# Rescheduling the one-time weight preparation and moving part of the early probability splitting from the vector engine to GpSimd

A Trainium2 kernel in raw Bass, reviewed for correctness before it was run.

## The reference

~~~python
import numpy as np
import jax
import jax.numpy as jnp
def _softmax(x, axis=-1):
    return jax.nn.softmax(x, axis=axis)
def _gelu(x):
    return jax.nn.gelu(x, approximate=True)
def _silu(x):
    return jax.nn.silu(x)
def _sigmoid(x):
    return jax.nn.sigmoid(x)
def _layernorm(x, axis=-1, eps=1e-05):
    m = jnp.mean(x, axis=axis, keepdims=True)
    v = jnp.var(x, axis=axis, keepdims=True)
    return (x - m) / jnp.sqrt(v + eps)
def _scatter_add(tgt, idx, src, axis=0):
    return tgt.at[idx].add(src)
def _segment_sum(src, seg, n):
    return jax.ops.segment_sum(src, seg, n)
kernel_name = 'mk_sandwich_d1_jaxref_r4_ea11cb'
def setup_inputs(seed: int=0):
    np.random.seed(seed)
    _w = jnp.asarray
    def _L0_attn_setup():
        import jax, jax.numpy as jnp
        import numpy as np
        D = 256
        K_LOW1 = D // 4
        K_LOW2 = D // 4
        def mix_precision_matmul(x, w):
            d = x.shape[-1]
            w1 = w[:K_LOW1]
            wh = w[K_LOW1:d - K_LOW2]
            w2 = w[d - K_LOW2:]
            y1 = jnp.matmul(x[..., :K_LOW1].astype(jnp.float16), w1.astype(jnp.float16)).astype(jnp.float32)
            yh = jnp.matmul(x[..., K_LOW1:d - K_LOW2], wh)
            y2 = jnp.matmul(x[..., d - K_LOW2:].astype(jnp.float16), w2.astype(jnp.float16)).astype(jnp.float32)
            return y1 + yh + y2
        key = jax.random.key(seed)
        k1, k2, k3, k4 = jax.random.split(key, 4)
        B, N, d = (8, 512, D)
        x = jax.random.normal(k1, (B, N, d), dtype=jnp.float32)
        weight_qkv = jax.random.normal(k2, (d, 3 * d), dtype=jnp.float32) * d ** (-0.5)
        out_w = jax.random.normal(k3, (d, d), dtype=jnp.float32) * d ** (-0.5)
        out_b = jax.random.normal(k4, (d,), dtype=jnp.float32) * 0.01
        return {'x': x, 'weight_qkv': weight_qkv, 'out_w': out_w, 'out_b': out_b}
    _L0_attn_in = _L0_attn_setup()
    def _L0_ffn_setup():
        import jax, jax.numpy as jnp
        import numpy as np
        DIM = 256
        def _reference_tuple_inner(x, W_r, W_k, W_v, mu_r, mu_k):
            B, T, C = x.shape
            x_prev = jnp.concatenate([jnp.zeros((B, 1, C), x.dtype), x[:, :-1, :]], axis=1)
            xr = mu_r * x + (1.0 - mu_r) * x_prev
            xk = mu_k * x + (1.0 - mu_k) * x_prev
            r = jax.nn.sigmoid(jnp.einsum('btc,dc->btd', xr, W_r))
            k = jnp.einsum('btc,dc->btd', xk, W_k)
            k_act = jnp.square(jax.nn.relu(k))
            out = r * jnp.einsum('btc,dc->btd', k_act, W_v)
            new_state = x[:, -1, :]
            return (out, new_state)
        key = jax.random.key(seed)
        ks = jax.random.split(key, 6)
        B, T, C = (8, 512, DIM)
        x = jax.random.normal(ks[0], (B, T, C), dtype=jnp.float32)
        s = 1.0 / np.sqrt(C)
        W_r = jax.random.uniform(ks[1], (C, C), jnp.float32, -s, s)
        W_k = jax.random.uniform(ks[2], (C, C), jnp.float32, -s, s)
        W_v = jax.random.uniform(ks[3], (C, C), jnp.float32, -s, s)
        mu_r = jax.random.uniform(ks[4], (C,), jnp.float32)
        mu_k = jax.random.uniform(ks[5], (C,), jnp.float32)
        return {'x': x, 'W_r': W_r, 'W_k': W_k, 'W_v': W_v, 'mu_r': mu_r, 'mu_k': mu_k}
    _L0_ffn_in = _L0_ffn_setup()
    _d = {'L0_attn_x': _L0_attn_in['x'], 'L0_attn_weight_qkv': _L0_attn_in['weight_qkv'], 'L0_attn_out_w': _L0_attn_in['out_w'], 'L0_attn_out_b': _L0_attn_in['out_b'], 'L0_ffn_W_r': _L0_ffn_in['W_r'], 'L0_ffn_W_k': _L0_ffn_in['W_k'], 'L0_ffn_W_v': _L0_ffn_in['W_v'], 'L0_ffn_mu_r': _L0_ffn_in['mu_r'], 'L0_ffn_mu_k': _L0_ffn_in['mu_k']}
    _x0 = _d['L0_attn_x']
    _d['L0_attn_x'] = jax.random.normal(jax.random.fold_in(jax.random.key(seed), 1), (4, 2048, 256), dtype=_x0.dtype)
    del _x0
    return _d
def reference(L0_attn_x, L0_attn_weight_qkv, L0_attn_out_w, L0_attn_out_b, L0_ffn_W_r, L0_ffn_W_k, L0_ffn_W_v, L0_ffn_mu_r, L0_ffn_mu_k):
    def _L0_attn_ref(x, weight_qkv, out_w, out_b):
        import jax, jax.numpy as jnp
        import numpy as np
        D = 256
        K_LOW1 = D // 4
        K_LOW2 = D // 4
        def mix_precision_matmul(x, w):
            d = x.shape[-1]
            w1 = w[:K_LOW1]
            wh = w[K_LOW1:d - K_LOW2]
            w2 = w[d - K_LOW2:]
            y1 = jnp.matmul(x[..., :K_LOW1].astype(jnp.float16), w1.astype(jnp.float16)).astype(jnp.float32)
            yh = jnp.matmul(x[..., K_LOW1:d - K_LOW2], wh)
            y2 = jnp.matmul(x[..., d - K_LOW2:].astype(jnp.float16), w2.astype(jnp.float16)).astype(jnp.float32)
            return y1 + yh + y2
        d = x.shape[-1]
        qkv = mix_precision_matmul(x, weight_qkv)
        q, k, v = jnp.split(qkv, 3, axis=-1)
        q = q / jnp.sqrt(jnp.asarray(d, dtype=q.dtype))
        qk = jnp.einsum('bqd,bkd->bqk', q, k)
        s = jax.nn.softmax(qk, axis=-1)
        y = jnp.einsum('bqk,bkd->bqd', s, v)
        return jnp.matmul(y, out_w.T) + out_b
    def _L0_ffn_ref(x, W_r, W_k, W_v, mu_r, mu_k):
        import jax, jax.numpy as jnp
        import numpy as np
        DIM = 256
        def _reference_tuple_inner(x, W_r, W_k, W_v, mu_r, mu_k):
            B, T, C = x.shape
            x_prev = jnp.concatenate([jnp.zeros((B, 1, C), x.dtype), x[:, :-1, :]], axis=1)
            xr = mu_r * x + (1.0 - mu_r) * x_prev
            xk = mu_k * x + (1.0 - mu_k) * x_prev
            r = jax.nn.sigmoid(jnp.einsum('btc,dc->btd', xr, W_r))
            k = jnp.einsum('btc,dc->btd', xk, W_k)
            k_act = jnp.square(jax.nn.relu(k))
            out = r * jnp.einsum('btc,dc->btd', k_act, W_v)
            new_state = x[:, -1, :]
            return (out, new_state)
        return _reference_tuple_inner(x, W_r, W_k, W_v, mu_r, mu_k)[0]
    x = L0_attn_x
    x = x + _layernorm(_L0_attn_ref(_layernorm(x, axis=-1), L0_attn_weight_qkv, L0_attn_out_w, L0_attn_out_b), axis=-1)
    x = x + _layernorm(_L0_ffn_ref(_layernorm(x, axis=-1), L0_ffn_W_r, L0_ffn_W_k, L0_ffn_W_v, L0_ffn_mu_r, L0_ffn_mu_k), axis=-1)
    return x
_drawn_inputs = setup_inputs
def setup_inputs(seed=0):
    import zlib
    import numpy as np
    out = dict(_drawn_inputs(seed))
    spreads = {}
    factors = {}
    for name, (base, spread) in spreads.items():
        noise = np.random.default_rng([zlib.crc32(name.encode()), seed]).standard_normal(out[name].shape)
        drawn = base * np.exp(spread * noise) if base else spread * noise
        out[name] = jnp.asarray(drawn.astype(out[name].dtype))
    for name, factor in factors.items():
        out[name] = (out[name] * factor).astype(out[name].dtype)
    return out
~~~

## The kernel before

This version passed the check below.

Parts that the change does not touch are left out, as marked.

~~~python
from contextlib import ExitStack
import concourse.bass as bass
from concourse import mybir
F32 = mybir.dt.float32
F32R = mybir.dt.float32r
F16 = mybir.dt.float16
ALU = mybir.AluOpType
ACT = mybir.ActivationFunctionType
AX = mybir.AxisListType
P = 128
BLK = 512
EPS = 1e-5
LN2 = 0.6931471805599453
def sandwich(nc, x, w_qkv, out_w, out_b, w_r, w_k, w_v, mu_r, mu_k, out):
    NB, N, D = x.shape
    LOW = D // 4
    HALVES = D // P
    NJ = N // BLK
    NT = BLK // P
    NC = N // BLK
    NKT = N // P
    RT = 2
    ROWS = RT * P
    UNITS = RT * NC
    PER = N // ROWS
    H = NB * PER
    STEPS = NKT // UNITS
    RING = 3
    assert D == 2 * P and N % BLK == 0 and NJ == 4 and NT == 4 and UNITS == 8 and PER == 2 * NJ
    X_EXP = 11
    A_EXP = 15
    Q_EXP = X_EXP + A_EXP - 11
    P_EXP = 15
    W_EXP = 15
    MIX_EXP = 11
    LEAST = 2.0 ** -20
    SCALE = float(D) ** -0.5
    EXP = (4, 8)
    HIGH = (10, 13)
    LOWER = (11, 14)
    FIRST_EXP = (7, 8)
    FIRST_HIGH = (7, 9)
    FIRST_LOWER = (10, 13)
    TURN_P = (15, 18)
    INVERT = 18
    VALUES = 23
    LOAD_RES = 25
    Y_HIGH = 31
    Y_LOW = 31
    PROJECT = 33
    ATTEND = 33
    ATT_RSQRT = 34
    ATT_NORM = 34
    RESIDUAL = 35
    RES_STATS = 36
    RES_RSQRT = 39
    MIX_IN = 39
    TURN = 41
    XT = 41
    DIFF = 41
    MIX = (44, 45)
    SPLIT = 47
    SPLIT_LOW = 47
    RECEPT = 50
    KEYS = 50
    RECEPT_OUT = 53
    SQUARE = 52
    SQUARE_LOW = 52
    FEED = 55
    GATE = 55
    GATE_STATS = 56
    GATE_RSQRT = 56
    GATE_NORM = 57
    FINISH = 58
    STORE = 63
    QUERY = -6
    Q_HIGH = -6
    Q_LOW = -3
    PREP, PREP_EVERY = 18, 12
    PREP_LOAD, PREP_STATS, PREP_RSQRT, PREP_NORM, PREP_HIGH, PREP_LOWER, PREP_TURN = -8, 0, 1, 2, 4, 6, 7
    FOLD_AT, WEIGHTS_AT, VAL_AT, PEAKS_AT, PEAKS_TURN_AT, DIAGONAL_AT, SPREAD_AT, TOPS_AT = 3, 5, 6, 8, 11, 12, 15, 16
    W_HIGH_AT, W_LOW_AT = (17, 19), (18, 20)
    SLOTS = UNITS * (H - 1) + STORE + 1
    DRAIN = H - 1
    xb = x.rearrange("b (j t p) d -> b j p t d", p=P, t=NT)
    xh = x.rearrange("b (j t p) d -> (b j) p t d", p=P, t=RT)
    oh = out.rearrange("b (j t p) d -> (b j) p t d", p=P, t=RT)
    ctx = ExitStack()
    with ctx:
        def sb(name, shape, dt=F32):
            return ctx.enter_context(nc.sbuf_tensor(name, shape, dt))
        def sem(name):
            return ctx.enter_context(nc.semaphore(name))
        def bank(name):
            return ctx.enter_context(nc.psum_tensor(name, [P, BLK], F32))
        ident = sb("ident", [P, P])
        twos = sb("twos", [P, P])
        OUT, KEY, REC, VAL = range(4)
# ... lines 99 to 108 left out
        PEAKS = 7
# ... lines 110 to 139 left out
        q_lo = sb("q_lo", [P, 2, HALVES, ROWS], F16)
        probs = sb("probs", [P, 2, RT, N])
        p_hi = sb("p_hi", [P, 2, N], F16)
        p_lo = sb("p_lo", [P, 2, N], F16)
        pt_hi = sb("pt_hi", [P, 2, NKT, ROWS], F16)
        pt_lo = sb("pt_lo", [P, 2, NKT, ROWS], F16)
# ... lines 146 to 183 left out
        S = [bank(f"S{i}") for i in range(RING)]
        Y = [bank(f"Y{i}") for i in range(2)]
        M = [bank(f"M{i}") for i in range(3)]
        QUERY_BANK = TURN_BANK = M[0]
        REC_BANK = FEED_BANK = M[1]
        KEY_BANK = OUT_BANK = M[2]
# ... lines 190 to 197 left out
        def at(k, offset):
            h, rest = divmod(k - offset, UNITS)
            return h if rest == 0 and 0 <= h < H else None
        def begun(k, offset):
            return min(max((k - offset) // UNITS + 1, 0), H)
        def exp_at(k, first, later):
            for t in range(RT):
                h = at(k, first[t])
                if h == 0:
                    return h, t
                h = at(k, later[t])
                if h is not None and h > 0:
                    return h, t
            return None
        def prep(k, offset):
# ... lines 213 to 216 left out
            return None
        qk_in = sem("qk_in"); vo_in = sem("vo_in"); w_in = sem("w_in"); vec_in = sem("vec_in")
        ident_zero = sem("ident_zero"); ident_made = sem("ident_made"); consts_made = sem("consts_made")
        w_half_made = sem("w_half_made"); w_rounded = sem("w_rounded"); w_turned = sem("w_turned")
# ... lines 221 to 224 left out
        val_kept = sem("val_kept"); row_norms = sem("row_norms"); peaks_made = sem("peaks_made")
        peaks_turned = sem("peaks_turned"); peak_kept = sem("peak_kept"); diag_made = sem("diag_made")
        peaks_spread = sem("peaks_spread"); top_made = sem("top_made"); mix_top_made = sem("mix_top_made")
        inv_top_made = sem("inv_top_made"); weight_scale_made = sem("weight_scale_made")
        row_square_made = sem("row_square_made"); inv_row_made = sem("inv_row_made"); parts_made = sem("parts_made")
        scales_made = sem("scales_made"); feed_part_made = sem("feed_part_made"); sum_inverted = sem("sum_inverted")
        w_hi_made = sem("w_hi_made"); w_lo_made = sem("w_lo_made")
        x_in = [sem(f"x_in{i}") for i in range(NJ)]
        pre_stats = sem("pre_stats"); pre_moments = sem("pre_moments"); pre_eps = sem("pre_eps")
        pre_rstd = sem("pre_rstd"); pre_normed = sem("pre_normed")
        plane_hi_made = sem("plane_hi_made"); plane_lo_made = sem("plane_lo_made")
        xt_in = [sem(f"xt_in{i}") for i in range(NC)]
        q_done = sem("q_done"); q_hi_made = sem("q_hi_made"); q_lo_made = sem("q_lo_made")
        s_done = sem("s_done"); s_copied = sem("s_copied"); max_made = sem("max_made"); bias_made = sem("bias_made")
        exp_made = sem("exp_made"); p_hi_made = sem("p_hi_made"); p_lo_made = sem("p_lo_made")
        pt_in = [sem(f"pt_in{i}") for i in range(RT)]
        pv_done = sem("pv_done"); y_hi_made = sem("y_hi_made"); y_lo_made = sem("y_lo_made")
        inv_made = sem("inv_made"); o_done = sem("o_done"); att_made = sem("att_made")
        res_in = [sem(f"res_in{i}") for i in range(2)]
        stored = [sem(f"stored{i}") for i in range(2)]
        a_stats = sem("a_stats"); a_moments = sem("a_moments"); a_eps_added = sem("a_eps_added")
        a_mean_turned = sem("a_mean_turned"); a_rstd_made = sem("a_rstd_made"); a_shift_made = sem("a_shift_made")
        att_normed = sem("att_normed"); res_made = sem("res_made")
        r_stats = sem("r_stats"); r_moments = sem("r_moments"); r_eps_added = sem("r_eps_added")
        r_rstd_made = sem("r_rstd_made"); mix_in_made = sem("mix_in_made")
        mix_in_turned = sem("mix_in_turned"); xt_made = sem("xt_made"); carried = sem("carried")
        diff_made = sem("diff_made"); mixed_made = sem("mixed_made"); xm_hi_made = sem("xm_hi_made")
        xm_lo_made = sem("xm_lo_made")
        key_done = sem("key_done"); relu_made = sem("relu_made"); sq_made = sem("sq_made"); sq_hi_made = sem("sq_hi_made")
# ... lines 254 to 265 left out
        QK_COLS, V_COLS = slice(0, 2 * D), slice(2 * D, 3 * D)
        STAGED = (out_w, w_k, w_r, w_v)
        QK_BANK, FOLD_BANK, PEAK_BANK, PEAKS_BANK = Y[1], M[2], M[0], Y[0]
        TURN_BANKS = [S[0], S[1], Y[0], M[1], M[1], Y[1], Y[0]]
        first = [xs[:, 0], xs[:, 1], gate.rearrange("p i t d -> p (i t) d"), att.rearrange("p i t d -> p (i t) d")]
        WEIGHTS = ((REC, TURN_BANKS[5]), (OUT, FOLD_BANK), (KEY, TURN_BANKS[4]), (VAL, relu))
# ... lines 272 to 275 left out
        def _(sp):
            def load_x(n):
                b, i = divmod(n, NJ)
                to, done = rows_of(n), x_in[n % NJ]
                sp.dma_start(to[:, :, 0:LOW], xb[b, i, :, :, D - LOW:D]).then_inc(done, 16)
                sp.dma_start(to[:, :, LOW:2 * LOW], xb[b, i, :, :, 0:LOW]).then_inc(done, 16)
                sp.dma_start(to[:, :, 2 * LOW:D], xb[b, i, :, :, LOW:D - LOW]).then_inc(done, 16)
            def reload_x(n):
                sp.wait_ge(plane_lo_made, NJ if n < NJ + 2 else n - 1)
                load_x(n)
            def load_qkv(cols, done):
                sp.dma_start(stage_qkv[0][0:LOW, cols], w_qkv[D - LOW:D, cols]).then_inc(done, 16)
                sp.dma_start(stage_qkv[0][LOW:P, cols], w_qkv[0:LOW, cols]).then_inc(done, 16)
                sp.dma_start(stage_qkv[1][:, cols], w_qkv[LOW:D - LOW, cols]).then_inc(done, 16)
            def turn_planes(n):
                b, i = divmod(n, NJ)
                kts = slice(i * NT, (i + 1) * NT)
                if b >= 2 and i == 0:
                    sp.wait_ge(s_done, (b - 1) * PER * UNITS)
                sp.wait_ge(plane_lo_made, n + 1)
                sp.dma_start_transpose(turned[:, b % 2, kts].rearrange("p k l t -> p (k l) t"),
                                       planes[:, b % 2, kts].rearrange("p k l d -> p (k l d)")).then_inc(xt_in[i], 16)
            def turn_probs(h, t):
                a, cols = h % 2, slice(t * P, (t + 1) * P)
                if h == 1 and t == 0:
                    sp.wait_ge(w_turned, 7)
                if h >= 2 and t == 0:
                    sp.wait_ge(pv_done, h - 1)
                sp.wait_ge(p_hi_made, h * RT + t + 1)
                sp.dma_start_transpose(pt_hi[:, a, :, cols], p_hi[:, t, :]).then_inc(pt_in[t], 16)
                sp.wait_ge(p_lo_made, h * RT + t + 1)
                sp.dma_start_transpose(pt_lo[:, a, :, cols], p_lo[:, t, :]).then_inc(pt_in[t], 16)
            def load_residual(h):
                if h >= 2:
                    sp.wait_ge(res_made, (h - 1) * RT)
                sp.dma_start(x_res[:, h % 2], xh[h]).then_inc(res_in[h % 2], 16)
            def store(h):
                sp.wait_ge(out_made, (h + 1) * RT)
                sp.dma_start(oh[h], gate[:, h % 2]).then_inc(stored[h % 2], 16)
            def load_weight(i):
                sp.dma_start(stage_w[:, i], STAGED[i].rearrange("(h p) c -> p h c", p=P)).then_inc(vo_in if i == 0 else w_in, 16)
            load_qkv(QK_COLS, qk_in)
            for n in range(NJ):
                load_x(n)
            load_qkv(V_COLS, vo_in)
# ... lines 321 to 327 left out
            turn_planes(3)
            sp.dma_start(bias_row[:, :], out_b.rearrange("(a n) -> a n", a=1).broadcast_to([P, D])).then_inc(vec_in, 16)
            for i, m in enumerate((mu_r, mu_k)):
                for h in range(HALVES):
                    sp.dma_start(mu[:, i, h:h + 1], m[h * P:(h + 1) * P].rearrange("(p a) -> p a", a=1)).then_inc(vec_in, 16)
            for k in range(SLOTS):
                for t in range(RT):
# ... lines 335 to 344 left out
            for i in range(2):
                sp.wait_ge(stored[i], H // 2 * 16)
        @block.gpsimd
        def _(pool):
# ... lines 349 to 393 left out
            def att_rsqrt(h):
                pool.wait_ge(a_moments, (h + 1) * RT)
                pool.tensor_tensor(avar[:, :], amv[:, :, 1], eps[:, :], ALU.add).then_inc(a_eps_added, 1)
                if h < DRAIN:
                    pool.tensor_tensor(aminus[:, :], zeros[:, :], amv[:, :, 0], ALU.subtract).then_inc(a_mean_turned, 1)
                pool.wait_ge(a_eps_added, h + 1)
                pool.tensor_tensor(arstd[:, :], avar[:, :], minus_half[:, 0:RT], ALU.pow).then_inc(a_rstd_made, 1)
# ... lines 401 to 409 left out
            def gate_rsqrt(h):
# ... lines 411 to 414 left out
                if h < DRAIN:
                    pool.tensor_tensor(gminus[:, :], zeros[:, :], gmv[:, :, 0], ALU.subtract).then_inc(g_mean_turned, 1)
                pool.wait_ge(g_eps_added, h + 1)
                pool.tensor_tensor(grstd[:, :], gvar[:, :], minus_half[:, 0:RT], ALU.pow).then_inc(g_rstd_made, 1)
# ... lines 419 to 430 left out
            def differences(h):
                pool.wait_ge(xt_made, h + 1)
                pool.wait_ge(carried, h + 1)
                pool.tensor_tensor(diff[:, :, :], xt[:, h % 2, :, 1:ROWS + 1], xt[:, h % 2, :, 0:ROWS],
                                   ALU.subtract).then_inc(diff_made, 1)
            def carry(h):
                if h + 1 == H:
# ... lines 438 to 444 left out
            def split_low(h):
                for i in range(2):
                    pool.wait_ge(xm_hi_made, h * 2 + i + 1)
                    pool.tensor_tensor(xm_lo[:, i], mixed[:, i], xm_hi[:, i], ALU.subtract).then_inc(xm_lo_made, 1)
            def squares_low(h):
                pool.wait_ge(sq_made, h + 1)
                pool.wait_ge(sq_hi_made, h + 1)
                pool.tensor_tensor(sq_lo[:, :, :], square[:, :, :], sq_hi[:, :, :], ALU.subtract).then_inc(sq_lo_made, 1)
            def finish(h):
                for t in range(RT):
                    pool.wait_ge(g_normed, h * RT + t + 1)
                    pool.tensor_tensor(gate[:, h % 2, t, :], gate[:, h % 2, t, :], res[:, h % 4, t, :],
                                       ALU.add).then_inc(out_made, 1)
            def planes_low(n):
                pool.wait_ge(plane_hi_made, n + 1)
                pool.tensor_tensor(planes[:, 0, n * NT:(n + 1) * NT, 2, :], rows_of(n)[:, :, P:D],
                                   planes[:, 0, n * NT:(n + 1) * NT, 1, :], ALU.subtract).then_inc(plane_lo_made, 1)
            pre_rsqrt(0)
            pre_rsqrt(1)
            pre_rsqrt(2)
            planes_low(1)
            pre_rsqrt(3)
            planes_low(2)
            planes_low(3)
            for k in range(SLOTS):
                if k == TOPS_AT + 1:
                    scales()
                if (h := at(k, SQUARE_LOW)) is not None and h < DRAIN:
                    squares_low(h)
                if (h := at(k, GATE_RSQRT)) is not None:
                    gate_rsqrt(h)
                if (h := at(k, ATT_RSQRT)) is not None:
                    att_rsqrt(h)
                if (h := at(k, RES_RSQRT)) is not None:
                    res_rsqrt(h)
                if (h := at(k, RESIDUAL)) is not None and h < DRAIN:
                    add_attention(h)
                if (h := at(k, DIFF)) is not None:
                    if h < DRAIN:
                        differences(h)
                    carry(h)
                if (h := at(k, SPLIT_LOW)) is not None and h < DRAIN:
                    split_low(h)
                if (n := prep(k, PREP_RSQRT)) is not None:
                    pre_rsqrt(n)
                if (h := at(k, FINISH)) is not None and h < DRAIN:
                    finish(h)
        @block.scalar
        def _(act):
# ... lines 494 to 503 left out
            def row_norms_of():
                act.wait_ge(w_in, (len(STAGED) - 1) * 16)
                for e in range(HALVES):
                    act.activation(square[:, e, :], stage_w[:, KEY, e], ACT.Square,
                                   accum_out=peaks[:, ROW_0 + e:ROW_0 + e + 1]).then_inc(row_norms, 1)
            def keep_val():
                act.wait_ge(w_turned, 7)
                copy(relu[:, :, :], pair(TURN_BANKS[6][:, :])).then_inc(val_kept, 1)
            def weight_high(i):
                w, from_ = WEIGHTS[i]
                act.wait_ge(weight_scale_made, 1)
                act.activation(wt_hi[:, w], folded(from_), ACT.Identity,
# ... lines 516 to 519 left out
            def planes_high(n):
                b, i = divmod(n, NJ)
                if b >= 2 and i == 0:
                    act.wait_ge(pv_done, (b - 1) * PER)
                act.wait_ge(pre_normed, (n + 1) * NT)
# ... lines 525 to 531 left out
            def exponents(h, t):
                act.wait_ge(bias_made, h * RT + t + 1)
                if t == 0 and h >= 4:
                    act.wait_ge(att_made, (h - 3) * RT)
                act.activation(probs[:, h % 2, t, :], probs[:, h % 2, t, :], ACT.Exp, bias=exp_bias[:, t:t + 1],
                               scale=kappa[:, 0:1], accum_out=row_sum[:, h % 4, t:t + 1]).then_inc(exp_made, 1)
            def probs_high(h, t):
                act.wait_ge(exp_made, h * RT + t + 1)
                if h >= 1:
                    act.wait_ge(pt_in[t], 32 * h)
                copy(p_hi[:, t, :], probs[:, h % 2, t, :]).then_inc(p_hi_made, 1)
            def attended_high(h):
                act.wait_ge(pv_done, h + 1)
# ... lines 545 to 598 left out
            for k in range(SLOTS):
                if (h := at(k, Y_HIGH)) is not None:
                    attended_high(h)
                if (ht := exp_at(k, FIRST_EXP, EXP)) is not None:
                    exponents(*ht)
                if (ht := exp_at(k, FIRST_HIGH, HIGH)) is not None:
                    probs_high(*ht)
                if (h := at(k, ATT_NORM)) is not None and h < DRAIN:
                    attention_norm(h)
                if (h := at(k, XT)) is not None:
                    mix_in_out(h)
                if (h := at(k, RECEPT_OUT)) is not None:
                    receptance(h)
                if (h := at(k, SQUARE)) is not None:
                    squares(h)
                if (h := at(k, SPLIT)) is not None:
                    split_high(h)
                if (h := at(k, Q_HIGH)) is not None and h >= 1:
                    query_high(h)
                if (h := at(k, GATE_NORM)) is not None and h < DRAIN:
                    gate_norm(h)
                if (n := prep(k, PREP_HIGH)) is not None:
                    planes_high(n)
                if k == VAL_AT:
                    row_norms_of()
                    keep_val()
                for i in range(2):
                    if k == W_HIGH_AT[i]:
                        weight_high(2 * i)
                        weight_high(2 * i + 1)
        @block.vector
        def _(dve):
            def pre_stats_of(n):
                i = n % 2
                dve.wait_ge(x_in[n % NJ], (n // NJ + 1) * 48)
                for t in range(NT):
                    dve.bn_stats(pst[:, i, t, :], rows_of(n)[:, t, :]).then_inc(pre_stats, 1)
            def pre_moments_of(n):
                i = n % 2
                dve.wait_ge(pre_stats, (n + 1) * NT)
                dve.sem_inc(waited, 1)
                for t in range(NT):
                    dve.bn_aggr(pmv[:, i, t, :], pst[:, i, t, :]).then_inc(pre_moments, 1)
            def pre_norm(n):
                i = n % 2
                dve.wait_ge(pre_rstd, n + 1)
                for t in range(NT):
                    o = rows_of(n)[:, t, :]
                    dve.tensor_scalar(o, o, pmv[:, i, t, 0:1], prstd[:, i, t:t + 1],
                                      ALU.subtract, ALU.mult).then_inc(pre_normed, 1)
            def planes_low(n):
                b, i = divmod(n, NJ)
                kts = slice(i * NT, (i + 1) * NT)
                dve.wait_ge(plane_hi_made, n + 1)
                dve.tensor_tensor(planes[:, b % 2, kts, 2, :], rows_of(n)[:, :, P:D], planes[:, b % 2, kts, 1, :],
                                  ALU.subtract).then_inc(plane_lo_made, 1)
            def weight_scale():
                dve.wait_ge(qk_multiplied, 1)
# ... lines 657 to 661 left out
                dve.reciprocal(w_inv[:, :], w_sum[:, :]).then_inc(w_inv_made, 1)
                dve.tensor_scalar(kappa[:, :], w_sum[:, :], SCALE * 2.0 ** -22, None, ALU.mult).then_inc(kappa_made, 1)
                dve.tensor_scalar(minus_kappa[:, :], w_sum[:, :], -SCALE * 2.0 ** -22, None, ALU.mult).then_inc(kappa_made, 1)
                dve.wait_ge(w_inv_made, 1)
                dve.tensor_scalar(w_scale[:, :], w_inv[:, :], 2.0 ** A_EXP, None, ALU.mult).then_inc(w_scale_made, 1)
            def qk_low():
                dve.wait_ge(qk_hi_made, 1)
                dve.scalar_tensor_tensor(out=qk_lo[:, :, :], in0=pair(QK_BANK[:, :]), scalar=w_scale[:, 0:1],
                                         in1=qk_hi[:, :, :], op0=ALU.mult, op1=ALU.subtract).then_inc(qk_lo_made, 1)
            def weight_low(i):
                w, from_ = WEIGHTS[i]
                dve.wait_ge(w_hi_made, i + 1)
                dve.scalar_tensor_tensor(out=wt_lo[:, w], in0=folded(from_), scalar=weight_scale_of[:, w:w + 1],
                                         in1=wt_hi[:, w], op0=ALU.mult, op1=ALU.subtract).then_inc(w_lo_made, 1)
            def peaks_of():
                dve.wait_ge(w_in, (len(STAGED) - 1) * 16)
                dve.wait_ge(vec_in, (1 + 2 * HALVES) * 16)
                dve.tensor_reduce(peaks[:, KEY:VAL + 1], stage_w[:, KEY:VAL + 1].rearrange("p w h c -> p w (h c)"), AX.X,
                                  ALU.max, apply_absolute_value=True).then_inc(peaks_made, 1)
                dve.tensor_reduce(peaks[:, MU:MU + 1], mu.rearrange("p i h -> p (i h)"), AX.X, ALU.max,
                                  apply_absolute_value=True).then_inc(peaks_made, 1)
                dve.wait_ge(out_multiplied, 1)
                dve.tensor_reduce(peaks[:, OUT:OUT + 1], FOLD_BANK[:, :], AX.X, ALU.max,
                                  apply_absolute_value=True).then_inc(peaks_made, 1)
            def diagonal_of_peaks():
                dve.wait_ge(peaks_turned, 1)
                dve.tensor_reduce(peak_of[:, :], PEAKS_BANK[0:PEAKS, 0:P], AX.X, ALU.max).then_inc(peak_kept, 1)
                dve.wait_ge(peak_kept, 1)
                dve.tensor_scalar(peak_diag[:, :], ident[0:PEAKS, 0:PEAKS], peak_of[:, 0:1], None, ALU.mult).then_inc(diag_made, 1)
            def tops():
                dve.wait_ge(peaks_spread, 1)
                dve.tensor_scalar(top[:, :], PEAKS_BANK[:, 0:PEAKS], LEAST, None, ALU.max).then_inc(mix_top_made, 1)
                dve.wait_ge(mix_top_made, 1)
                dve.tensor_scalar(top[:, MU:MU + 1], top[:, MU:MU + 1], 1.0, None, ALU.add).then_inc(top_made, 1)
                dve.wait_ge(top_made, 1)
                dve.reciprocal(inv_top[:, :], top[:, :]).then_inc(inv_top_made, 1)
                dve.wait_ge(inv_top_made, 1)
                dve.tensor_scalar(weight_scale_of[:, :], inv_top[:, OUT:VAL + 1], 2.0 ** W_EXP, None,
                                  ALU.mult).then_inc(weight_scale_made, 1)
            def query_low(h):
                dve.wait_ge(q_hi_made, h + 1)
                dve.scalar_tensor_tensor(out=q_lo[:, h % 2], in0=pair(QUERY_BANK[:, :]), scalar=2.0 ** -Q_EXP,
                                         in1=q_hi[:, h % 2], op0=ALU.mult, op1=ALU.subtract).then_inc(q_lo_made, 1)
            def score_out(k):
                h, u = divmod(k, UNITS)
                t, c = unit(h, u)
                dve.wait_ge(s_done, k + 1)
                if c == 0 and h >= 2:
                    dve.wait_ge(p_lo_made, (h - 2) * RT + t + 1)
                dve.tensor_scalar(probs[:, h % 2, t, c * BLK:(c + 1) * BLK], S[k % RING][:, :], 1.0, None, ALU.mult, ALU.max,
                                  accum_out=chunk_max[:, t, c:c + 1]).then_inc(s_copied, 1)
                if c == NC - 1:
                    row_bias(h, t, k)
            def row_bias(h, t, k):
                n = h * RT + t + 1
                dve.wait_ge(s_copied, k + 1)
                dve.tensor_scalar(max_copy[:, t, :], chunk_max[:, t, :], 1.0, None, ALU.mult, ALU.max,
                                  accum_out=row_max[:, t:t + 1]).then_inc(max_made, 1)
                dve.wait_ge(max_made, n)
                dve.tensor_scalar(exp_bias[:, t:t + 1], row_max[:, t:t + 1], minus_kappa[:, 0:1], P_EXP * LN2,
                                  ALU.mult, ALU.add).then_inc(bias_made, 1)
            def probs_low(h, t):
                dve.wait_ge(p_hi_made, h * RT + t + 1)
                dve.tensor_tensor(p_lo[:, t, :], probs[:, h % 2, t, :], p_hi[:, t, :], ALU.subtract).then_inc(p_lo_made, 1)
            def attended_low(h):
                dve.wait_ge(y_hi_made, h + 1)
                dve.scalar_tensor_tensor(out=y_lo[:, :, :], in0=pair(Y[h % 2][:, :]), scalar=2.0 ** -(P_EXP + X_EXP),
                                         in1=y_hi[:, :, :], op0=ALU.mult, op1=ALU.subtract).then_inc(y_lo_made, 1)
            def inverse_sums(h):
                dve.wait_ge(exp_made, (h + 1) * RT)
                dve.reciprocal(inv_sum[:, h % 4, :], row_sum[:, h % 4, :]).then_inc(sum_inverted, 1)
                dve.wait_ge(sum_inverted, h + 1)
                dve.tensor_scalar(inv_sum[:, h % 4, :], inv_sum[:, h % 4, :], top[:, OUT:OUT + 1], None,
                                  ALU.mult).then_inc(inv_made, 1)
            def attention(h):
                dve.wait_ge(inv_made, h + 1)
                dve.wait_ge(o_done, h + 1)
                for t in range(RT):
# ... lines 740 to 758 left out
            def mix_in(h):
                dve.wait_ge(r_rstd_made, h + 1)
                for t in range(RT):
                    dve.tensor_scalar(att[:, h % 2, t, :], res[:, h % 4, t, :], rmv[:, t, 0:1], rrstd[:, t:t + 1],
                                      ALU.subtract, ALU.mult).then_inc(mix_in_made, 1)
            def mix(h, i):
                dve.wait_ge(diff_made, h + 1)
# ... lines 766 to 793 left out
            def differences(h):
                dve.wait_ge(xt_made, h + 1)
                dve.wait_ge(carried, h + 1)
                dve.tensor_tensor(diff[:, :, :], xt[:, h % 2, :, 1:ROWS + 1], xt[:, h % 2, :, 0:ROWS],
                                   ALU.subtract).then_inc(diff_made, 1)
            def split_low(h):
                for i in range(2):
                    dve.wait_ge(xm_hi_made, h * 2 + i + 1)
                    dve.tensor_tensor(xm_lo[:, i], mixed[:, i], xm_hi[:, i], ALU.subtract).then_inc(xm_lo_made, 1)
            def squares_low(h):
                dve.wait_ge(sq_made, h + 1)
                dve.wait_ge(sq_hi_made, h + 1)
                dve.tensor_tensor(sq_lo[:, :, :], square[:, :, :], sq_hi[:, :, :], ALU.subtract).then_inc(sq_lo_made, 1)
            def finish(h):
                for t in range(RT):
# ... lines 809 to 811 left out
            def attention_norm(h):
                dve.wait_ge(a_rstd_made, h + 1)
                for t in range(RT):
                    o = att[:, h % 2, t, :]
                    dve.tensor_scalar(o, o, amv[:, t, 0:1], arstd[:, t:t + 1], ALU.subtract, ALU.mult).then_inc(att_normed, 1)
            def gate_norm(h):
                dve.wait_ge(g_rstd_made, h + 1)
                for t in range(RT):
                    o = gate[:, h % 2, t, :]
                    dve.tensor_scalar(o, o, gmv[:, t, 0:1], grstd[:, t:t + 1], ALU.subtract, ALU.mult).then_inc(g_normed, 1)
            pre_stats_of(0)
            pre_moments_of(0)
# ... lines 824 to 830 left out
            qk_low()
            pre_norm(1)
            pre_moments_of(2)
            pre_stats_of(3)
            pre_norm(2)
            pre_moments_of(3)
            query_low(0)
            pre_norm(3)
            dve.wait_ge(kappa_made, 2)
            for k in range(SLOTS):
                if k < H * UNITS:
                    score_out(k)
                if (h := at(k, Y_LOW)) is not None:
                    attended_low(h)
                if (ht := exp_at(k, FIRST_LOWER, LOWER)) is not None:
                    probs_low(*ht)
                if (h := at(k, ATTEND)) is not None:
                    attention(h)
                    attention_stats(h)
                if (h := at(k, ATT_NORM)) is not None and h >= DRAIN:
                    attention_norm(h)
                if (h := at(k, RESIDUAL)) is not None and h >= DRAIN:
                    add_attention(h)
                if (h := at(k, DIFF)) is not None and h >= DRAIN:
                    differences(h)
                if (h := at(k, SPLIT_LOW)) is not None and h >= DRAIN:
                    split_low(h)
                if (h := at(k, SQUARE_LOW)) is not None and h >= DRAIN:
                    squares_low(h)
                if (h := at(k, GATE)) is not None:
                    gated(h)
                if (h := at(k, GATE_STATS)) is not None:
                    gated_stats(h)
                if (h := at(k, GATE_NORM)) is not None and h >= DRAIN:
                    gate_norm(h)
                if (h := at(k, FINISH)) is not None and h >= DRAIN:
                    finish(h)
                if (h := at(k, RES_STATS)) is not None:
# ... lines 869 to 871 left out
                        mix(h, i)
                if (h := at(k, MIX_IN)) is not None:
                    mix_in(h)
                if (h := at(k, Q_LOW)) is not None and h >= 1:
                    query_low(h)
                if (h := at(k, INVERT)) is not None:
                    inverse_sums(h)
                if (n := prep(k, PREP_STATS)) is not None:
                    pre_stats_of(n)
                    pre_moments_of(n)
                if (n := prep(k, PREP_NORM)) is not None:
                    pre_norm(n)
                if (n := prep(k, PREP_LOWER)) is not None:
                    planes_low(n)
                if k == PEAKS_AT:
                    peaks_of()
                if k == DIAGONAL_AT:
                    diagonal_of_peaks()
                if k == TOPS_AT:
                    tops()
                for i in range(2):
                    if k == W_LOW_AT[i]:
                        weight_low(2 * i)
                        weight_low(2 * i + 1)
        @block.tensor
        def _(pe):
            def three(out_, a_hi, a_lo, b_hi, b_lo, start, stop):
                pe.matmul(out_, a_hi, b_hi, start=start, stop=False)
                pe.matmul(out_, a_hi, b_lo, start=False, stop=False)
                return pe.matmul(out_, a_lo, b_hi, start=False, stop=stop)
            def queries(h):
                b, i = divmod(h, PER)
                pe.wait_ge(xt_in[i // 2], 16 * (b + 1))
                kts = slice(i * RT, (i + 1) * RT)
                low, high, rest = (turned[:, b % 2, kts, l, :] for l in range(3))
                for m in range(HALVES):
                    cols = slice(m * P, (m + 1) * P)
                    to = pair(QUERY_BANK[:, :])[:, m, :]
# ... lines 910 to 915 left out
            def scores(k):
# ... lines 917 to 919 left out
                if u == 0:
                    pe.wait_ge(q_lo_made, h + 1)
                if h % PER == 0 and t == 0:
                    pe.wait_ge(xt_in[c], 16 * (b + 1))
                if k >= RING:
# ... lines 925 to 933 left out
            def attend(h, kt):
                b = h // PER
                if kt == 0:
# ... lines 937 to 942 left out
                    if h == 1:
                        pe.wait_ge(w_lo_made, 1)
                to = pair(Y[h % 2][:, :])
                low, high, rest = (planes[:, b % 2, kt, l, :] for l in range(3))
# ... lines 947 to 951 left out
                pe.matmul(to[:, 1, :], high, p_l, start=False, stop=False, skip_group_check=True)
                mm = pe.matmul(to[:, 1, :], rest, p_h, start=False, stop=final, skip_group_check=True)
                if final:
                    mm.then_inc(pv_done, 1)
            def by_rows(to, a_hi, a_lo, w, done):
                for t in range(RT):
                    rows = slice(t * P, (t + 1) * P)
                    for e in range(HALVES):
                        mm = three(to[:, t * D:(t + 1) * D], a_hi[:, e, rows], a_lo[:, e, rows],
                                   wt_hi[:, w, e, :], wt_lo[:, w, e, :], e == 0, e == HALVES - 1)
                mm.then_inc(done, 1)
            def project_out(h, k):
                pe.wait_ge(y_lo_made, h + 1)
                if h == 0:
                    pe.wait_ge(w_lo_made, len(WEIGHTS))
                if h >= 1:
                    pe.wait_ge(att_made, h * RT)
                if (keys_before := begun(k, KEYS)) > 0:
                    pe.wait_ge(relu_made, keys_before)
                by_rows(OUT_BANK, y_hi, y_lo, OUT, o_done)
            def turn_mix_in(h, k):
                pe.wait_ge(mix_in_made, (h + 1) * RT)
                pe.wait_ge(q_lo_made, begun(k, QUERY))
                for e in range(HALVES):
                    for t in range(RT):
                        mm = pe.transpose(TURN_BANK[:, e * ROWS + t * P:e * ROWS + (t + 1) * P],
                                          att[:, h % 2, t, e * P:(e + 1) * P], ident[:, :])
                mm.then_inc(mix_in_turned, 1)
            def receptance(h):
                pe.wait_ge(xm_lo_made, h * 2 + 1)
                if h >= 1:
                    pe.wait_ge(gated_made, h)
                by_rows(REC_BANK, xm_hi[:, 0], xm_lo[:, 0], REC, rec_done)
            def mix_keys(h, k):
                pe.wait_ge(xm_lo_made, h * 2 + 2)
                pe.wait_ge(att_made, RT * begun(k, PROJECT))
                for m in range(HALVES):
                    cols = slice(m * P, (m + 1) * P)
                    for e in range(HALVES):
                        mm = three(pair(KEY_BANK[:, :])[:, m, :], wt_hi[:, KEY, e, cols], wt_lo[:, KEY, e, cols],
                                   xm_hi[:, 1, e, :], xm_lo[:, 1, e, :], e == 0, e == HALVES - 1)
                mm.then_inc(key_done, 1)
            def feed(h):
                pe.wait_ge(sq_lo_made, h + 1)
                pe.wait_ge(rec_made, h + 1)
# ... lines 997 to 1024 left out
            for k in range(SLOTS):
# ... lines 1026 to 1039 left out
                if (h := at(k, FEED)) is not None:
                    feed(h)
                if (h := at(k, QUERY)) is not None and h >= 1:
                    pe.wait_ge(q_lo_made, h)
                    if (turned_before := begun(k, TURN)) > 0:
                        pe.wait_ge(xt_made, turned_before)
                    queries(h)
                if k == FOLD_AT:
                    multiply_weights(2, 3, FOLD_BANK, out_multiplied)
                if k == WEIGHTS_AT:
                    pe.wait_ge(w_in, (len(STAGED) - 1) * 16)
                    for i in range(4, 7):
                        turn_weight(i)
                if k == PEAKS_TURN_AT:
                    pe.wait_ge(peaks_made, 3)
                    pe.wait_ge(row_norms, HALVES)
                    pe.wait_ge(val_kept, 1)
                    pe.transpose(PEAKS_BANK[0:PEAKS, 0:P], peaks[:, :], ident[:, :]).then_inc(peaks_turned, 1)
                if k == SPREAD_AT:
                    pe.wait_ge(diag_made, 1)
                    pe.matmul(PEAKS_BANK[:, 0:PEAKS], twos[0:PEAKS, :], peak_diag[:, :], start=True,
                              stop=True).then_inc(peaks_spread, 1)
_INS = ["L0_attn_x", "L0_attn_weight_qkv", "L0_attn_out_w", "L0_attn_out_b", "L0_ffn_W_r", "L0_ffn_W_k",
        "L0_ffn_W_v", "L0_ffn_mu_r", "L0_ffn_mu_k"]
def kernel(**inputs):
# ... lines 1065 to 1069 left out
    for name in _INS:
        a = np.ascontiguousarray(inputs[name])
        arrays[f"in_{name}"] = a
        args.append(nc.dram_tensor(f"in_{name}", a.shape, mybir.dt.from_np(a.dtype), kind="ExternalInput").ap())
    shape = arrays["in_L0_attn_x"].shape
    out = nc.dram_tensor("out_x", shape, F32, kind="ExternalOutput").ap()
# ... lines 1076 to 1079 left out
~~~

## The change

The change lightens the vector engine's load in the opening slots. For the first three row groups, the low half of the first probability tile is computed on GpSimd, and the completion semaphore `p_lo_made` becomes one per tile so that each wait counts one sequence. The four weight splits are spread over separate slots: the two needed first come around slots 20 to 25, and the two needed from slot 50 come at 32 to 37. The weight peak reduction moves forward to slot 3, and the output projection waits only for the first two weight splits.

~~~diff
--- before.py
+++ after.py
@@ -77,10 +77,11 @@
     Q_HIGH = -6
     Q_LOW = -3
     PREP, PREP_EVERY = 18, 12
     PREP_LOAD, PREP_STATS, PREP_RSQRT, PREP_NORM, PREP_HIGH, PREP_LOWER, PREP_TURN = -8, 0, 1, 2, 4, 6, 7
-    FOLD_AT, WEIGHTS_AT, VAL_AT, PEAKS_AT, PEAKS_TURN_AT, DIAGONAL_AT, SPREAD_AT, TOPS_AT = 3, 5, 6, 8, 11, 12, 15, 16
-    W_HIGH_AT, W_LOW_AT = (17, 19), (18, 20)
+    FOLD_AT, WEIGHTS_AT, VAL_AT, WEIGHT_PEAKS_AT, PEAKS_AT, PEAKS_TURN_AT, DIAGONAL_AT, SPREAD_AT, TOPS_AT = 3, 5, 6, 3, 8, 11, 12, 15, 16
+    W_HIGH_AT, W_LOW_AT = (20, 22, 32, 34), (23, 25, 35, 37)
+    EARLY = 3
     SLOTS = UNITS * (H - 1) + STORE + 1
     DRAIN = H - 1
     xb = x.rearrange("b (j t p) d -> b j p t d", p=P, t=NT)
     xh = x.rearrange("b (j t p) d -> (b j) p t d", p=P, t=RT)
@@ -235,9 +236,9 @@
         plane_hi_made = sem("plane_hi_made"); plane_lo_made = sem("plane_lo_made")
         xt_in = [sem(f"xt_in{i}") for i in range(NC)]
         q_done = sem("q_done"); q_hi_made = sem("q_hi_made"); q_lo_made = sem("q_lo_made")
         s_done = sem("s_done"); s_copied = sem("s_copied"); max_made = sem("max_made"); bias_made = sem("bias_made")
-        exp_made = sem("exp_made"); p_hi_made = sem("p_hi_made"); p_lo_made = sem("p_lo_made")
+        exp_made = sem("exp_made"); p_hi_made = sem("p_hi_made"); p_lo_made = [sem(f"p_lo_made{t}") for t in range(RT)]
         pt_in = [sem(f"pt_in{i}") for i in range(RT)]
         pv_done = sem("pv_done"); y_hi_made = sem("y_hi_made"); y_lo_made = sem("y_lo_made")
         inv_made = sem("inv_made"); o_done = sem("o_done"); att_made = sem("att_made")
         res_in = [sem(f"res_in{i}") for i in range(2)]
@@ -302,9 +303,9 @@
                 if h >= 2 and t == 0:
                     sp.wait_ge(pv_done, h - 1)
                 sp.wait_ge(p_hi_made, h * RT + t + 1)
                 sp.dma_start_transpose(pt_hi[:, a, :, cols], p_hi[:, t, :]).then_inc(pt_in[t], 16)
-                sp.wait_ge(p_lo_made, h * RT + t + 1)
+                sp.wait_ge(p_lo_made[t], h + 1)
                 sp.dma_start_transpose(pt_lo[:, a, :, cols], p_lo[:, t, :]).then_inc(pt_in[t], 16)
             def load_residual(h):
                 if h >= 2:
                     sp.wait_ge(res_made, (h - 1) * RT)
@@ -458,17 +459,22 @@
             def planes_low(n):
                 pool.wait_ge(plane_hi_made, n + 1)
                 pool.tensor_tensor(planes[:, 0, n * NT:(n + 1) * NT, 2, :], rows_of(n)[:, :, P:D],
                                    planes[:, 0, n * NT:(n + 1) * NT, 1, :], ALU.subtract).then_inc(plane_lo_made, 1)
+            def probs_low(h):
+                pool.wait_ge(p_hi_made, h * RT + 1)
+                pool.tensor_tensor(p_lo[:, 0, :], probs[:, h % 2, 0, :], p_hi[:, 0, :], ALU.subtract).then_inc(p_lo_made[0], 1)
             pre_rsqrt(0)
             pre_rsqrt(1)
             pre_rsqrt(2)
             planes_low(1)
             pre_rsqrt(3)
             planes_low(2)
             planes_low(3)
             for k in range(SLOTS):
-                if k == TOPS_AT + 1:
+                if (ht := exp_at(k, FIRST_LOWER, LOWER)) is not None and ht[0] < EARLY and ht[1] == 0:
+                    probs_low(ht[0])
+                if k == TOPS_AT + 6:
                     scales()
                 if (h := at(k, SQUARE_LOW)) is not None and h < DRAIN:
                     squares_low(h)
                 if (h := at(k, GATE_RSQRT)) is not None:
@@ -621,12 +627,11 @@
                     planes_high(n)
                 if k == VAL_AT:
                     row_norms_of()
                     keep_val()
-                for i in range(2):
+                for i in range(len(WEIGHTS)):
                     if k == W_HIGH_AT[i]:
-                        weight_high(2 * i)
-                        weight_high(2 * i + 1)
+                        weight_high(i)
         @block.vector
         def _(dve):
             def pre_stats_of(n):
                 i = n % 2
@@ -672,13 +677,15 @@
                 w, from_ = WEIGHTS[i]
                 dve.wait_ge(w_hi_made, i + 1)
                 dve.scalar_tensor_tensor(out=wt_lo[:, w], in0=folded(from_), scalar=weight_scale_of[:, w:w + 1],
                                          in1=wt_hi[:, w], op0=ALU.mult, op1=ALU.subtract).then_inc(w_lo_made, 1)
-            def peaks_of():
+            def weight_peaks_of():
                 dve.wait_ge(w_in, (len(STAGED) - 1) * 16)
                 dve.wait_ge(vec_in, (1 + 2 * HALVES) * 16)
                 dve.tensor_reduce(peaks[:, KEY:VAL + 1], stage_w[:, KEY:VAL + 1].rearrange("p w h c -> p w (h c)"), AX.X,
                                   ALU.max, apply_absolute_value=True).then_inc(peaks_made, 1)
+            def peaks_of():
+                dve.wait_ge(vec_in, (1 + 2 * HALVES) * 16)
                 dve.tensor_reduce(peaks[:, MU:MU + 1], mu.rearrange("p i h -> p (i h)"), AX.X, ALU.max,
                                   apply_absolute_value=True).then_inc(peaks_made, 1)
                 dve.wait_ge(out_multiplied, 1)
                 dve.tensor_reduce(peaks[:, OUT:OUT + 1], FOLD_BANK[:, :], AX.X, ALU.max,
@@ -706,9 +713,9 @@
                 h, u = divmod(k, UNITS)
                 t, c = unit(h, u)
                 dve.wait_ge(s_done, k + 1)
                 if c == 0 and h >= 2:
-                    dve.wait_ge(p_lo_made, (h - 2) * RT + t + 1)
+                    dve.wait_ge(p_lo_made[t], h - 1)
                 dve.tensor_scalar(probs[:, h % 2, t, c * BLK:(c + 1) * BLK], S[k % RING][:, :], 1.0, None, ALU.mult, ALU.max,
                                   accum_out=chunk_max[:, t, c:c + 1]).then_inc(s_copied, 1)
                 if c == NC - 1:
                     row_bias(h, t, k)
@@ -721,9 +728,9 @@
                 dve.tensor_scalar(exp_bias[:, t:t + 1], row_max[:, t:t + 1], minus_kappa[:, 0:1], P_EXP * LN2,
                                   ALU.mult, ALU.add).then_inc(bias_made, 1)
             def probs_low(h, t):
                 dve.wait_ge(p_hi_made, h * RT + t + 1)
-                dve.tensor_tensor(p_lo[:, t, :], probs[:, h % 2, t, :], p_hi[:, t, :], ALU.subtract).then_inc(p_lo_made, 1)
+                dve.tensor_tensor(p_lo[:, t, :], probs[:, h % 2, t, :], p_hi[:, t, :], ALU.subtract).then_inc(p_lo_made[t], 1)
             def attended_low(h):
                 dve.wait_ge(y_hi_made, h + 1)
                 dve.scalar_tensor_tensor(out=y_lo[:, :, :], in0=pair(Y[h % 2][:, :]), scalar=2.0 ** -(P_EXP + X_EXP),
                                          in1=y_hi[:, :, :], op0=ALU.mult, op1=ALU.subtract).then_inc(y_lo_made, 1)
@@ -841,9 +848,9 @@
                 if k < H * UNITS:
                     score_out(k)
                 if (h := at(k, Y_LOW)) is not None:
                     attended_low(h)
-                if (ht := exp_at(k, FIRST_LOWER, LOWER)) is not None:
+                if (ht := exp_at(k, FIRST_LOWER, LOWER)) is not None and (ht[0] >= EARLY or ht[1] == 1):
                     probs_low(*ht)
                 if (h := at(k, ATTEND)) is not None:
                     attention(h)
                     attention_stats(h)
@@ -882,18 +889,19 @@
                 if (n := prep(k, PREP_NORM)) is not None:
                     pre_norm(n)
                 if (n := prep(k, PREP_LOWER)) is not None:
                     planes_low(n)
+                if k == WEIGHT_PEAKS_AT:
+                    weight_peaks_of()
                 if k == PEAKS_AT:
                     peaks_of()
                 if k == DIAGONAL_AT:
                     diagonal_of_peaks()
                 if k == TOPS_AT:
                     tops()
-                for i in range(2):
+                for i in range(len(WEIGHTS)):
                     if k == W_LOW_AT[i]:
-                        weight_low(2 * i)
-                        weight_low(2 * i + 1)
+                        weight_low(i)
         @block.tensor
         def _(pe):
             def three(out_, a_hi, a_lo, b_hi, b_lo, start, stop):
                 pe.matmul(out_, a_hi, b_hi, start=start, stop=False)
@@ -962,9 +970,9 @@
                 mm.then_inc(done, 1)
             def project_out(h, k):
                 pe.wait_ge(y_lo_made, h + 1)
                 if h == 0:
-                    pe.wait_ge(w_lo_made, len(WEIGHTS))
+                    pe.wait_ge(w_lo_made, 2)
                 if h >= 1:
                     pe.wait_ge(att_made, h * RT)
                 if (keys_before := begun(k, KEYS)) > 0:
                     pe.wait_ge(relu_made, keys_before)
@@ -978,8 +986,10 @@
                                           att[:, h % 2, t, e * P:(e + 1) * P], ident[:, :])
                 mm.then_inc(mix_in_turned, 1)
             def receptance(h):
                 pe.wait_ge(xm_lo_made, h * 2 + 1)
+                if h == 0:
+                    pe.wait_ge(w_lo_made, len(WEIGHTS))
                 if h >= 1:
                     pe.wait_ge(gated_made, h)
                 by_rows(REC_BANK, xm_hi[:, 0], xm_lo[:, 0], REC, rec_done)
             def mix_keys(h, k):
~~~

## The check

The check is the build for the chip, then a run in the instruction-level simulator with its race detector on. The run must end, and the outputs must be finite and agree with the reference within bounds. The ways it can end:

A. it passes
B. a data race: two accesses to the same memory (SBUF, PSUM or DRAM) that nothing orders, a PSUM bank conflict among them
C. a semaphore race: a wait that different increments can meet, or an increment or clear that is not ordered with a wait and can change what the wait sees
D. deadlock or hang: instructions wait on each other for ever, whether the build finds the cycle, the simulator stops, or the run times out
E. NaN or inf turns up in an output or on the way
F. wrong values: finite, but they differ from the reference by more than the check allows
G. a read of memory that was never written or still holds another tile's data, or an access out of bounds
H. the build refuses the kernel: no space, an operand or instruction that the hardware rules do not allow, or a check of the builder such as low-precision accumulation
I. the chip stops the program with an error

## The review, before the run

Constants from the shapes: H = 32, UNITS = 8, RT = 2, RING = 3.

**p_lo writers and counts.** GpSimd runs `probs_low(h)` for t = 0 at slots 10, 19 and 27. DVE skips exactly those through `ht[0] >= EARLY or ht[1] == 1`, and takes t = 0 again from h = 3 at slot 35. Each `p_lo_made[t]` therefore rises once per h. `sp.wait_ge(p_lo_made[t], h + 1)` and `dve.wait_ge(p_lo_made[t], h - 1)` translate the old counts correctly.

**Two engines on `p_lo_made[0]`.** GpSimd gives increments 1 to 3, and DVE gives 4 onward.
- DVE's fourth waits for `p_hi_made >= 7`. ACT gives that only after `pt_in[0] >= 96`, which includes the low transpose of h = 2, issued after `p_lo_made[0] >= 3`.
- DVE also waits for 3 directly at slot 32, in `score_out` for h = 4.

The increments cannot overlap.

**p_lo, p_hi and probs reuse.**
- The next p_lo write follows `p_hi_made`, and ACT's `act.wait_ge(pt_in[t], 32 * h)` requires both earlier transposes to have landed.
- That same wait keeps ACT from overwriting p_hi while GpSimd reads it.
- DVE overwrites `probs[:, h % 2, 0]` two groups later, behind `p_lo_made[0]`.
- ACT waits on `exp_made` before the high copy, so GpSimd sees finished exponentials.

**Deadlock.**
- GpSimd slot 10 needs ACT slot 7.
- GpSimd slot 19 needs ACT slot 18, which needs SP slot 15, which needs GpSimd slot 10.
- GpSimd slot 27 needs ACT slot 26, which needs SP slot 23, which needs GpSimd slot 19.
- DVE slots 16, 24 and 32 need GpSimd slots 10, 19 and 27.

Every edge points backwards in slots. `pre_rsqrt(4)` sits behind the slot 19 wait, but its consumer is `pre_norm` at slot 20.

**Weights and PSUM.** `WEIGHTS` order is REC in Y[1], OUT in M[2], KEY in M[1], VAL in `relu`. Highs run at 20, 22, 32, 34 and lows at 23, 25, 35, 37.
- Y[1] is first reused by `attend(1)` at slot 31, behind `w_lo_made >= 1`, which is REC.
- M[2] is reused by `project_out(0)` at slot 33, behind `w_lo_made >= 2`, which is OUT. Waiting for 4 here would now hang, because DVE's `attention(0)` at slot 33 precedes the lows at 35 and 37.
- M[1] is REC_BANK and FEED_BANK. Its first reuse is receptance at slot 50, behind `w_lo_made >= 4`.
- `relu` holds VAL until slot 37. The key activation that overwrites it follows `key_done`, after slot 50.
- On each bank ACT's read precedes DVE's read through `w_hi_made >= i + 1`.

**`mix_keys(0)`** has no `w_lo_made` wait of its own. It appears to follow `receptance` in PE order within slot 50, though that call order is not shown. Even reversed, `xm_lo_made >= 2` descends from DVE's mix at slots 44 and 45, after the lows at 35 and 37. `feed(0)` at 55 comes later on PE.

**Peaks.** `weight_peaks_of` at slot 3 waits for `w_in` 48 and `vec_in` 80. The bias and mu loads are issued before SP's slot loop, and the weight loads appear to be too. `turn_planes(3)`, which precedes the vector loads, needs only preamble work. `peaks_made` still reaches 3, and the columns are disjoint. The earlier read also helps if staging memory is reused.

**`scales()` at slot 22.** Its inputs come from slot 16. Its likely consumers, `mix_in_out` and the receptance stages, start at 41 or later. No GpSimd work between 17 and 22 depends on it.

**Operands and numerics.** The new GpSimd op touches only SBUF, which matters because the Trainium skill's GPSIMD reference says that engine has no PSUM access. It is the same kind of subtraction as the existing `squares_low`. No SBUF is added, only one semaphore.

**Least trusted place.** The hand-over of `p_lo_made[0]` between engines deserves the least trust, followed by any unshown use of the old scalar `p_lo_made`. Every use in view is converted.

A 88%, B 4%, C 3%, D 2%, E 0.5%, F 1%, G 0.5%, H 0.8%, I 0.2%.

Forecast: A

## The result

The version failed with a data race.

~~~text
RaceCondition: Single-core race (core 0)
WRITE(exp_bias) without proper synchronization with prior op READ(exp_bias) which is Activation instruction #19, but this WRITE is only synchronized with Activation instructions through #15.
Prior Instruction I-2034 : ACT Activation wait:S[bias_made]>=1 out=[dt.float32@probs_set:[[8192, 128], [1, 2048]], dt.float32@row_sum_set:[[8, 128], [1, 1]]] in=[dt.float32@probs_set:[[8192, 128], [1, 2048]], dt.float32@exp_bias_set:[[2, 128], [1, 1]], dt.float32@kappa_set:[[1, 128], [1, 1]], 0] func=ActivationFunctionType.Exp  update:S[exp_made]++1
Current Instruction I-3481 : DVE TensorScalarPtr wait:S[max_made]>=3 out=[dt.float32@exp_bias_set:[[2, 128], [1, 1]]] in=[dt.float32@row_max_set:[[2, 128], [1, 1]], dt.float32@minus_kappa_set:[[1, 128], [1, 1]], 10.39720770839918] op0=AluOpType.mult reverse0=False op1=AluOpType.add reverse1=False apply_transpose=False is_tensor_scalar_addr=False is_scalar_tensor_tensor=False is_tensor_tensor_scan=False negate_second_output=False  update:S[bias_made]++1
~~~

## The repair

A later version passed the same check. Against the failing version:

~~~diff
--- before.py
+++ after.py
@@ -715,18 +715,20 @@
                 dve.wait_ge(s_done, k + 1)
                 if c == 0 and h >= 2:
                     dve.wait_ge(p_lo_made[t], h - 1)
                 dve.tensor_scalar(probs[:, h % 2, t, c * BLK:(c + 1) * BLK], S[k % RING][:, :], 1.0, None, ALU.mult, ALU.max,
                                   accum_out=chunk_max[:, t, c:c + 1]).then_inc(s_copied, 1)
                 if c == NC - 1:
                     row_bias(h, t, k)
             def row_bias(h, t, k):
                 n = h * RT + t + 1
+                if h >= 1:
+                    dve.wait_ge(exp_made, n - RT)
                 dve.wait_ge(s_copied, k + 1)
                 dve.tensor_scalar(max_copy[:, t, :], chunk_max[:, t, :], 1.0, None, ALU.mult, ALU.max,
                                   accum_out=row_max[:, t:t + 1]).then_inc(max_made, 1)
                 dve.wait_ge(max_made, n)
                 dve.tensor_scalar(exp_bias[:, t:t + 1], row_max[:, t:t + 1], minus_kappa[:, 0:1], P_EXP * LN2,
                                   ALU.mult, ALU.add).then_inc(bias_made, 1)
             def probs_low(h, t):
                 dve.wait_ge(p_hi_made, h * RT + t + 1)
                 dve.tensor_tensor(p_lo[:, t, :], probs[:, h % 2, t, :], p_hi[:, t, :], ALU.subtract).then_inc(p_lo_made[t], 1)
~~~

## Why

**The fault is a wait that left the vector engine together with the work it guarded.** `exp_bias` has one column per tile. It is indexed `exp_bias[:, t:t + 1]`, with no `h` in the index, so every row group reuses the same two columns. DVE writes a column in `row_bias(h, t)` and ACT reads it in `exponents(h, t)`. `bias_made` orders the read after the write. No wait in `row_bias` orders the next write after the read: it waits only on `s_copied` and `max_made`, both incremented by DVE itself.

**What ordered it before.** DVE's `probs_low(h, t)` begins with `dve.wait_ge(p_hi_made, h * RT + t + 1)`. ACT gives that count in `probs_high`, after waiting on `exp_made`. The wait was written for `p_hi`, but it also told DVE that ACT had finished reading `exp_bias`.

**The trip in the message.** The write carries `S[max_made]>=3`, so `n = h * RT + t + 1 = 3`, which is `row_bias(1, 0)`. The read waits for `S[bias_made]>=1`, which is `exponents(0, 0)`, at ACT slot 7.

`unit` is left out. `EXP = (4, 8)` suggests that tile 0 of a later group takes its first four units, which puts `row_bias(1, 0)` in `score_out(11)`.
- Before the change, DVE ran `probs_low(0, 0)` at slot 10 and waited for `p_hi_made >= 1`, one slot earlier.
- After it, GpSimd does that work. DVE's next `p_hi_made` wait is `probs_low(0, 1)` at slot 13, too late.

The message's "through #15" agrees. DVE's last visible wait on ACT before slot 11 is `query_low(1)` at slot 5, answered by `query_high(1)` at ACT slot 2. After that ACT runs two row norms and the `keep_val` copy at slot 6, then `exponents(0, 0)`. If `query_high(1)` ends at #15 and the copy is one instruction, the exponential is #19.

**A second place appears exposed (not run on its own).** On the same unit order, `row_bias(2, 0)` falls at slot 19 and must follow `exponents(1, 0)` at ACT slot 12.
- The only earlier visible DVE wait that covered this was `weight_low` at slot 18, on `w_hi_made` from ACT slot 17.
- The change moves the first `weight_low` to slot 23.
- `probs_low(0, 1)` does not help, because `probs_high(0, 1)` is at ACT slot 9.

From `h = 3` the DVE wait for tile 1 of group `h - 2` covers it: `probs_high(h - 2, 1)` at ACT slot `8h - 3` follows `exponents(h - 1, 0)` at `8h - 4`.

**The repair.** It adds two lines to `row_bias`: `if h >= 1:` and `dve.wait_ge(exp_made, n - RT)`. Since `n - RT = (h - 1) * RT + t + 1`, this is exactly the count ACT gives when `exponents(h - 1, t)` completes. The wait sits before the write and applies to both tiles of every group from `h = 1`, so it covers both places without leaning on the slots of other waits. It cures the race rather than silencing the checker, and the version with it passed. The diff has no other changed line. The GpSimd split, the per-tile `p_lo_made` and the spread weights all remain.

The evidence does not settle whether slot 19 would have been reported too; the message names one race. It also does not show what values a late ACT would have produced.

## On a chip

The hazard is real on a chip too: the Trainium skill's "Trainium Architecture — The Big Picture" says the engines run independently and that unsynchronised access to the same memory is a real hazard. By the code, an ACT running late would exponentiate group 0 with group 1's row maximum; a smaller maximum could push values scaled to 2^15 past fp16 range. Whether the timing would ever let DVE get that far ahead is not shown.

## The review in hindsight

The review missed it, giving B 4%. The gap opens at "DVE skips exactly those through `ht[0] >= EARLY or ht[1] == 1`". That statement is true, but it was followed up only as a matter of counts on `p_lo_made`. The review did not ask what the wait removed with the skipped call, `dve.wait_ge(p_hi_made, h * RT + t + 1)`, ordered besides the operands of the subtraction.

The section "p_lo, p_hi and probs reuse" then checked only buffers named in the moved instruction. `exp_bias` was never mentioned, though `row_bias` is printed. Its write has no wait on ACT, and its column index contains only `t`. Asking which DVE line waits for `exponents(0, 0)` before `row_bias(1, 0)` would have led to the moved wait, with the next one at slot 13.

The weights section had a similar gap. It traced banks and consumers for the new slots, but not that `weight_low` at slot 18 was also a DVE wait on ACT.

The counts, the `p_lo_made[0]` hand-over and the deadlock trace are consistent with the passing repair, which keeps every wait they name and adds one.

## What to carry to other kernels

When work moves from one engine to another, or to a later slot, list every wait the old engine loses, and for each one ask what else that engine writes that the signalling engine reads, and what else it reads or writes that the signalling engine writes. Start with small single-buffered operands such as per-row biases, whose index lacks the trip number. A wait placed beside the overwrite, counting the reader's own completion, moves with the overwrite, though its count and the deadlock trace must be checked again after a reschedule; order borrowed from an unrelated wait can vanish when that wait moves.
